# A change to a kernel

A Trainium2 kernel in raw Bass. Each change is traced through the code before it is run; then its result is given, and at the end why.

## The inputs

From the reference program:

~~~python
kernel_name = 'mk_prb_d1_jaxref_r8_ce2649'
_drawn_inputs = setup_inputs
def setup_inputs(seed: int=0):
    np.random.seed(seed)
    _w = jnp.asarray
    def _L0_attn_setup():
        import jax, jax.numpy as jnp
        import numpy as np
        N_HEADS = 16
        D_HEAD = 128
        D_MODEL = 256
        MAXLEN = 256
        key = jax.random.key(seed)
        ks = jax.random.split(key, 9)
        b, t = (2, 256)
        hd = N_HEADS * D_HEAD
        init = 0.02
        return {'x': jax.random.normal(ks[0], (b, t, D_MODEL), dtype=jnp.float32), 'Wq': jax.random.normal(ks[1], (D_MODEL, hd), dtype=jnp.float32) * init, 'bq': jnp.zeros((hd,), dtype=jnp.float32), 'Wk': jax.random.normal(ks[2], (D_MODEL, hd), dtype=jnp.float32) * init, 'bk': jnp.zeros((hd,), dtype=jnp.float32), 'Wv': jax.random.normal(ks[3], (D_MODEL, hd), dtype=jnp.float32) * init, 'bv': jnp.zeros((hd,), dtype=jnp.float32), 'Wo': jax.random.normal(ks[4], (hd, D_MODEL), dtype=jnp.float32) * init, 'bo': jnp.zeros((D_MODEL,), dtype=jnp.float32)}
    _L0_attn_in = _L0_attn_setup()
    def _L0_ffn_setup():
        import jax, jax.numpy as jnp
        import numpy as np
        DIM_IN = 256
        DIM_HIDDEN = 1024
        key = jax.random.key(seed)
        k_x, k_g, k_u, k_d = jax.random.split(key, 4)
        s_in = 1.0 / np.sqrt(DIM_IN)
        s_hid = 1.0 / np.sqrt(DIM_HIDDEN)
        x = jax.random.normal(k_x, (4, 256, DIM_IN), dtype=jnp.float32)
        w_gate = jax.random.uniform(k_g, (DIM_HIDDEN, DIM_IN), jnp.float32, -s_in, s_in)
        w_up = jax.random.uniform(k_u, (DIM_HIDDEN, DIM_IN), jnp.float32, -s_in, s_in)
        w_down = jax.random.uniform(k_d, (DIM_IN, DIM_HIDDEN), jnp.float32, -s_hid, s_hid)
        return {'x': x, 'w_gate': w_gate, 'w_up': w_up, 'w_down': w_down}
    _L0_ffn_in = _L0_ffn_setup()
    _d = {'L0_attn_x': _L0_attn_in['x'], 'L0_attn_Wq': _L0_attn_in['Wq'], 'L0_attn_bq': _L0_attn_in['bq'], 'L0_attn_Wk': _L0_attn_in['Wk'], 'L0_attn_bk': _L0_attn_in['bk'], 'L0_attn_Wv': _L0_attn_in['Wv'], 'L0_attn_bv': _L0_attn_in['bv'], 'L0_attn_Wo': _L0_attn_in['Wo'], 'L0_attn_bo': _L0_attn_in['bo'], 'L0_ffn_w_gate': _L0_ffn_in['w_gate'], 'L0_ffn_w_up': _L0_ffn_in['w_up'], 'L0_ffn_w_down': _L0_ffn_in['w_down']}
    _x0 = _d['L0_attn_x']
    _d['L0_attn_x'] = jax.random.normal(jax.random.fold_in(jax.random.key(seed), 1), (4, 1024, 256), dtype=_x0.dtype)
    del _x0
    return _d
def setup_inputs(seed=0):
    import zlib
    import numpy as np
    out = dict(_drawn_inputs(seed))
    spreads = {'L0_attn_bq': (0.0, 0.8),
     'L0_attn_bk': (0.0, 0.8),
     'L0_attn_bv': (0.0, 0.1),
     'L0_attn_bo': (0.0, 0.1)}
    factors = {'L0_attn_Wq': 8.0, 'L0_attn_Wk': 8.0}
    for name, (base, spread) in spreads.items():
        noise = np.random.default_rng([zlib.crc32(name.encode()), seed]).standard_normal(out[name].shape)
        drawn = base * np.exp(spread * noise) if base else spread * noise
        out[name] = jnp.asarray(drawn.astype(out[name].dtype))
    for name, factor in factors.items():
        out[name] = (out[name] * factor).astype(out[name].dtype)
    return out
~~~

## The kernel

This version passes the check below. Parts that the changes do not touch are left out, as marked.

~~~python
from contextlib import ExitStack
import numpy as np
import concourse.bass as bass
from concourse import mybir
F32 = mybir.dt.float32
F32R = mybir.dt.float32r
ALU = mybir.AluOpType
ACT = mybir.ActivationFunctionType
AX_X = mybir.AxisListType.X
P = 128
B, T, D = 4, 1024, 256
NH, DH = 16, 128
HD = NH * DH
HID = 1024
KT = D // P
BANK = 512
EPS = 1e-5
SCALE = float(np.float32(1.0) / np.sqrt(np.float32(DH)))
MASKED = -1e30
CH = 512
NC = B * T // CH
CT = CH // P
NT = B * T // P
HT = HID // P
NHD = B * NH
NI = T // P
NG = NHD * NI
# ... lines 28 to 37 stand in the diff
HILO = ((0, 0), (0, 1), (1, 0))
T_BANKS = [sum((j + 4) // 4 for j in range(i + 1)) for i in range(NI)]
def t_banks_through(g):
    return T_BANKS[-1] * (g // NI) + T_BANKS[g % NI] if g >= 0 else 0
def pv_parts(g):
    n, i = divmod(g, NI)
    return [(n - back, *PV_AT[i + back * NI]) for back in (1, 0) if i + back * NI in PV_AT and 0 <= n - back < NHD]
# ... lines 45 to 48 left out
def pv_key_tile(n, kt):
    return pv_count(n, max(at for at, (_, k0, k1) in PV_AT.items() if k0 <= kt < k1))
def chunks_done(g):
    return [(n, kc) for n, kc, _, k1 in pv_parts(g) if k1 == VT * (kc + 1)]
def weight_slots(i, bank):
    tiles = list(range(VT * bank, min(VT * (bank + 1), i + 1)))
    return tiles[::-1] if bank else tiles
def score_cols(i):
    L = (i + 1) * P
# ... lines 58 to 91 stand in the diff
            bank[piece] = g % 2 if piece in early[g] and g < NG and g % NI < 4 else "m"
    return before, early, late, order, bank
def plan_splits():
    before = [("Wk", 0), ("Wv", 0), ("Wk", 1)]
    at = {}
    for n in range(NHD):
        r = n % 2
        if n + 2 < NHD:
            at.setdefault((n, 1), []).append(("Wk", n + 2))
        if r == 0 and n // 2 + 1 < NHD // 2:
            at.setdefault((n, 2), []).append(("Wv", n // 2 + 1))
        if r == 1:
            at.setdefault((n, 3), []).append(("Wo", n // 2))
    order = list(before)
    for key in sorted(at):
        order += at[key]
    return before, at, {s: j for j, s in enumerate(order)}
# ... lines 109 to 119 stand in the diff
    hi_count, c = {}, 0
    for piece in pieces:
# ... lines 122 to 127 stand in the diff
    out_rows = out.rearrange("b t d -> (b t) d").rearrange("(n p) d -> p n d", p=P)
    Wq_rows = Wq.rearrange("(k p) n -> p k n", p=P)
    Wk_rows = Wk.rearrange("(k p) n -> p k n", p=P)
    Wv_rows = Wv.rearrange("(k p) n -> p k n", p=P)
    Wo_rows = Wo.rearrange("(h p) n -> p h n", p=P)
    ctx = ExitStack()
    with ctx:
        def sb(name, shape, dt, where=ctx):
            return where.enter_context(nc.sbuf_tensor(name, shape, dt))
        def sb2(name, shape, where=ctx):
            return [sb(f"{name}_{part}", shape, F32R, where) for part in ("hi", "lo")]
        def sem(name):
            return ctx.enter_context(nc.semaphore(name))
        ident = sb("ident", [P, P], F32)
        mask = sb("mask", [P, P], F32)
        bias_rows = sb("bias_rows", [3 * NH, P], F32)
        bias = sb("bias", [P, 3 * NH], F32)
        bqs_sb = sb("bqs_sb", [P, RQ], F32)
        bq_sb, bk_sb, bv_sb = (bias[:, j * NH:(j + 1) * NH] for j in range(3))
        a = ExitStack()
        raw_w = sb("raw_w", [P, 3 * KT * HID], F32, a)
        sil = sb("sil", [P, 2, CH], F32, a)
        y_stage = sb("y_stage", [P, 2, 2, D], F32, a)
        wgT = sb2("wgT", [P, KT, HID], a)
        wuT = sb2("wuT", [P, KT, HID], a)
# ... lines 153 to 159 stand in the diff
        mean_var = sb("mean_var", [P, NT, 2], F32, a)
        var_eps = sb("var_eps", [P, NT], F32, a)
        std = sb("std", [P, NT], F32, a)
        rstd = sb("rstd", [P, NT], F32, a)
        newton = sb("newton", [P, NT], F32, a)
        a.close()
        wg_raw = raw_w[:, 0:KT * HID].rearrange("p (n d) -> p n d", d=D)
# ... lines 167 to 176 stand in the diff
        pT_full = sb2("pT_full", [P, VT, BANK])
        pT_diag = sb2("pT_diag", [P, VT * (VT + 1), P])
# ... lines 179 to 190 stand in the diff
        def pb(name, cols):
            return ctx.enter_context(nc.psum_tensor(name, [P, cols], F32))
        s_ps = [pb("s_ps0", 2 * BANK), pb("s_ps1", 2 * BANK)]
        t_ps = [pb("t_ps0", BANK), pb("t_ps1", BANK)]
        o_ps = pb("o_ps", BANK)
        m_ps = pb("m_ps", BANK)
        s_x = [sem(f"s_x{n}") for n in range(NC)]
        s_wg, s_wu = ([sem(f"s_{w}{half}") for half in range(2)] for w in ("wg", "wu"))
        s_wd, s_wqraw = sem("s_wd"), sem("s_wqraw")
# ... lines 200 to 205 stand in the diff
        s_base = [sem(f"s_base{j}") for j in range(NY)]
        s_out = [sem(f"s_out{j}") for j in range(NY)]
        s_const, s_biasT, s_bcol, s_bqs = sem("s_const"), sem("s_biasT"), sem("s_bcol"), sem("s_bqs")
        s_stat = sem("s_stat")
# ... lines 210 to 212 left out
        s_ta = sem("s_ta")
        s_tahi = sem("s_tahi")
        s_talo = sem("s_talo")
        s_gate, s_up = sem("s_gate"), sem("s_up")
        s_silu, s_h = sem("s_silu"), sem("s_h")
        s_hidhi, s_hid = sem("s_hidhi"), sem("s_hid")
        s_xbo = sem("s_xbo")
        s_down = sem("s_down")
        s_ffn = sem("s_ffn")
        s_wqhi, s_wq = sem("s_wqhi"), sem("s_wq")
# ... lines 223 to 227 left out
        s_norm = sem("s_norm")
        s_t = sem("s_t")
        s_thi, s_tlo = sem("s_thi"), sem("s_tlo")
        s_pv = sem("s_pv")
# ... lines 232 to 242 stand in the diff
        a_first = [("wg", 0, 0), ("wg", 1, 0), ("x", 0, 0), ("x", 0, 1), ("wu", 0, 0), ("wu", 1, 0)]
        a_after = {(0, 0): [("wg", 0, 1), ("wg", 1, 1)], (0, 1): [("wu", 0, 1), ("wu", 1, 1)],
                   (0, 2): [("wd", 0), ("wd", 1)], (0, 4): [("wd", 2), ("wd", 3)]}
        for c in range(NC - 1):
            a_after[c, 3] = [("x", c + 1, kt) for kt in range(KT)]
# ... lines 248 to 253 stand in the diff
            return j - 3 if j < A_WIDE else j - 1
        def a_dst(b, part):
            if b[0] == "x":
                return xnT_a[part][:, b[1] % 2, b[2], :]
            if b[0] == "wd":
                return wdT[part][:, 2 * b[1]:2 * b[1] + 2, :].rearrange("p n d -> p (n d)")
            _, kt, half = b
            return (wgT if b[0] == "wg" else wuT)[part][:, kt, half * BANK:(half + 1) * BANK]
        def pT_written(t, i, bank):
# ... lines 263 to 268 left out
        def pT_read(t, kc, kt):
# ... lines 270 to 272 left out
            first = (VT - 1 - k) * (VT + 1) if kc else k * (VT + 1) + 1 + k
            return t["diag"][:, first:first + VT - k, :].rearrange("p n t -> p (n t)")
        def t_ps_used(tb, i, bank):
            cols = len(weight_slots(i, bank)) * P
            return t_ps[tb % 2][:, 0:cols].rearrange("p (n t) -> p n t", t=P)
        pT = [{"full": pT_full[part], "diag": pT_diag[part]} for part in range(2)]
        def o_slot(n, kc):
            pair = n // 2
            if n % 2 == 0:
                freed_by = ("y", pair - 1, 2 * kc + 1)
                dst = [t[:, kc * BANK:(kc + 1) * BANK] for t in oT_even]
            else:
                freed_by = ("y", pair, 1) if kc else ("y", pair - 1, 3)
                dst = [t[:, :] for t in oT_odd]
# ... lines 287 to 290 left out
        def _(eng):
            def load_x(c):
                eng.dma_start(x_sb[:, c * CT:(c + 1) * CT, :], x_rows[:, c * CT:(c + 1) * CT, :]).then_inc(s_x[c], 16)
            def load_half(raw, w, half, done):
                n = slice(half * HT // 2, (half + 1) * HT // 2)
                eng.dma_start(raw[:, n, :], w.rearrange("(n p) d -> p n d", p=P)[:, n, :]).then_inc(done[half], 16)
            load_x(0)
            for half in range(2):
# ... lines 299 to 310 stand in the diff
                for part in range(2):
                    eng.dma_start(xnT_dram[b, part][:, :, half * CH:(half + 1) * CH],
                                  xnT_a[part][:, c % 2, :, :].bitcast(F32)).then_inc(s_xst[c % 2], 16)
            def store_base(c):
                for d in range(2):
# ... lines 316 to 340 stand in the diff
                    eng.wait_ge(s_split, split_no[("Wk", n - 2)] + 1)
                eng.dma_start(wk_raw[:, n % 2, :, :], Wk_rows[:, :, h * DH:(h + 1) * DH]).then_inc(s_wkraw[n % 2], 16)
            def load_wv(pair):
                h = 2 * pair % NH
                if pair >= 1:
                    eng.wait_ge(s_split, split_no[("Wv", pair - 1)] + 1)
                eng.dma_start(wv_raw[:, :, :], Wv_rows[:, :, h * DH:(h + 2) * DH]).then_inc(s_wvraw, 16)
            def load_wo(pair):
                h = 2 * pair % NH
                if pair >= 1:
                    eng.wait_ge(s_split, split_no[("Wo", pair - 1)] + 1)
                eng.dma_start(wo_raw[:, :, :], Wo_rows[:, h:h + 2, :]).then_inc(s_woraw, 16)
            def load_base(b, j):
                if b >= 1:
                    eng.wait_ge(s_out[j], 16 * b)
                t0 = b * NI + 2 * j
                eng.dma_start(y[:, 2 * j:2 * j + 2, :], base_rows[:, t0:t0 + 2, :]).then_inc(s_base[j], 16)
            def store_out(b, j):
# ... lines 359 to 368 stand in the diff
                load_base(0, j)
            for n in range(NHD):
                b = n // NH
                if n + 2 < NHD:
                    load_wk(n + 2)
                if n % 2 == 0 and n // 2 + 1 < NHD // 2:
# ... lines 375 to 377 left out
                if n % NH == 0 and n:
                    for j in range(NY):
                        store_out(b - 1, j)
                        load_base(b, j)
# ... lines 382 to 387 stand in the diff
                eng.wait_ge(s_out[j], 16 * B)
        @block.gpsimd
        def _(eng):
            eng.memset(ident[:, :], 0.0).then_inc(s_const, 1)
            eng.memset(mask[:, :], 0.0).then_inc(s_const, 1)
            eng.wait_ge(s_const, 2)
            eng.affine_select(out=ident[:, :], in_=ident[:, :], compare_op=ALU.not_equal, fill=1.0,
# ... lines 395 to 398 left out
            def split(dst, src, sem_hi, sem_lo, index):
                count[id(sem_hi)] = count.get(id(sem_hi), 0) + 1
                eng.tensor_scalar(index(dst[0]), src, 1.0, 1.0, ALU.mult, ALU.mult).then_inc(sem_hi, 1)
                eng.wait_ge(sem_hi, count[id(sem_hi)])
                eng.tensor_tensor(index(dst[1]), src, index(dst[0]), ALU.subtract).then_inc(sem_lo, 1)
            for c in range(NC):
                for ht in range(HT):
                    u = c * HT + ht
                    if ht == 0:
                        eng.wait_ge(s_xn, c + 1)
                        eng.wait_ge(s_bo, 16)
# ... lines 410 to 427 stand in the diff
                    eng.wait_ge(s_wkraw[j % 2], 16 * (j // 2 + 1))
                    if j >= 2:
                        eng.wait_ge(s_fill, piece_no[("K", j - 2, 1)] + 1)
                    split(wk, wk_raw[:, j % 2, :, :], s_splithi, s_split, lambda t: t[:, j % 2, :, :])
                elif what == "Wv":
                    eng.wait_ge(s_wvraw, 16 * (j + 1))
                    if j:
                        eng.wait_ge(s_fill, piece_no[("V", j - 1, 3)] + 1)
                    split(wv, wv_raw[:, :, :], s_splithi, s_split, lambda t: t[:, :, :])
                else:
                    eng.wait_ge(s_woraw, 16 * (j + 1))
                    if j:
# ... lines 440 to 450 stand in the diff
            for g in range(NG + 1):
                if g >= 1:
                    j, L = g - 1, ((g - 1) % NI + 1) * P
                    eng.wait_ge(s_inv, j + 1)
                    eng.tensor_scalar(prob[:, j % 3, 0:L], prob[:, j % 3, 0:L], inv_sum[:, j % 4:j % 4 + 1], 1.0,
                                      ALU.mult, ALU.mult).then_inc(s_norm, 1)
                if g == NG:
                    break
# ... lines 459 to 466 left out
        def _(eng):
# ... lines 468 to 471 left out
            def part_hi(b):
                j = a_bank_no[b]
                eng.wait_ge(s_ta, j + 1)
                if b[0] == "x" and b[1] >= 2:
# ... lines 476 to 481 stand in the diff
            for c in range(NC):
                for ht in range(HT):
                    u = c * HT + ht
                    eng.wait_ge(s_gate, u + 1)
                    if u >= 2:
                        eng.wait_ge(s_hid, u - 1)
                    eng.activation(sil[:, u % 2, :], s_ps[u % 2][:, 0:CH], ACT.Silu).then_inc(s_silu, 1)
                    if ht == 1 and c + 1 < len(std_groups):
# ... lines 490 to 500 stand in the diff
                eng.wait_ge(s_yst[slot], 16 * NC)
            def piece_out(piece):
                what, j, m = piece
                ps = piece_ps(piece)
                if what == "y":
                    return
                eng.wait_ge(s_fill, piece_no[piece] + 1)
                if what == "K":
                    if j >= 2 and m == 0:
                        eng.wait_ge(s_qk, NI * (j - 1))
                    h = j % NH
# ... lines 512 to 532 stand in the diff
                j = g - 1
                if 0 <= j < NG:
                    L = (j % NI + 1) * P
                    eng.wait_ge(s_max, j + 1)
                    if j >= 3:
                        eng.wait_ge(s_t, t_banks_through(j - 3))
                    c0, c1 = score_cols(j % NI)
                    eng.activation(prob[:, j % 3, 0:L], s_ps[j % 2][:, c0:c1], ACT.Exp,
                                   bias=neg_max[:, j % 4:j % 4 + 1],
# ... lines 542 to 544 left out
                for n, kc in chunks_done(g):
                    eng.wait_ge(s_pv, pv_chunk(n, kc))
                    dst, freed_by = o_slot(n, kc)
# ... lines 548 to 550 left out
                    eng.activation(dst[0], o_ps[:, :], ACT.Identity, bias=bv_sb[:, h:h + 1]).then_inc(s_ohi, 1)
# ... lines 552 to 564 left out
        def _(eng):
            chain = [0]
            def link(ins):
                chain[0] += 1
                ins.then_inc(s_stat, 1)
                eng.wait_ge(s_stat, chain[0])
            def statistics(c):
                eng.wait_ge(s_x[c], 16)
                for t in range(CT):
                    ins = eng.bn_stats(stats[:, t, :], x_sb[:, c * CT + t, :])
                link(ins)
                for t in range(CT):
                    ins = eng.bn_aggr(mean_var[:, c * CT + t, :], stats[:, t, :])
# ... lines 578 to 591 left out
            def normed(c):
                if c:
                    eng.wait_ge(s_ta, a_bank_no[("x", c - 1, KT - 1)] + 1)
                for j in range(CT):
                    t = c * CT + j
                    ins = eng.tensor_scalar(xn_sb[:, j, :], x_sb[:, t, :], mean_var[:, t, 0:1], rstd[:, t:t + 1],
                                            ALU.subtract, ALU.mult)
                ins.then_inc(s_xn, 1)
            def part_lo(b):
                j = a_bank_no[b]
                eng.wait_ge(s_tahi, j + 1)
                eng.tensor_tensor(a_dst(b, 1), a_ps(j)[:, :], a_dst(b, 0), ALU.subtract).then_inc(s_talo, 1)
            def base_out(c):
                eng.wait_ge(s_xbo, c + 1)
                for d in range(2):
                    eng.wait_ge(s_down, 2 * c + d + 1)
                    if c:
                        eng.wait_ge(s_yst[d], 16 * c)
# ... lines 610 to 615 stand in the diff
            normed(0)
            for b in a_first:
                part_lo(b)
            for c in range(NC):
                for ht in range(HT):
                    u = c * HT + ht
                    if c == 0 and ht == 1:
# ... lines 623 to 629 left out
                    eng.wait_ge(s_up, u + 1)
                    eng.wait_ge(s_silu, u + 1)
                    eng.tensor_tensor(sil[:, u % 2, :], sil[:, u % 2, :], s_ps[u % 2][:, CH:2 * CH], ALU.mult)\
                       .then_inc(s_h, 1)
                    if ht == 1 and c + 1 < len(std_groups):
                        inverse_std(c + 1)
                    if ht == 2 and c + 1 < NC:
# ... lines 637 to 645 stand in the diff
            for slot in range(2):
                eng.wait_ge(s_yst[slot], 16 * NC)
# ... lines 648 to 655 stand in the diff
                    if pair == 0:
                        eng.wait_ge(s_base[m], 16 * (b + 1))
                    if pair:
                        eng.wait_ge(s_pout, out_count[("y", j - 1, m)])
                    rows = y[:, 2 * m:2 * m + 2, :].rearrange("p n d -> p (n d)")
                    eng.tensor_tensor(rows, ps, rows, ALU.add).then_inc(s_pout, 1)
                    return
                eng.wait_ge(s_fillhi, hi_count[piece])
                if what == "K":
                    h, cols = j % NH, slice(m * BANK, (m + 1) * BANK)
                    eng.scalar_tensor_tensor(out=k[1][:, j % 2, cols], in0=ps, scalar=bk_sb[:, h:h + 1],
                                             in1=k[0][:, j % 2, cols], op0=ALU.add, op1=ALU.subtract)\
                       .then_inc(s_pout, 1)
                else:
                    hi, lo = (t[:, j % 2, 2 * m:2 * m + 2, :].rearrange("p n d -> p (n d)") for t in v)
                    eng.tensor_tensor(lo, ps, hi, ALU.subtract).then_inc(s_pout, 1)
            for piece in before:
                piece_out(piece)
            for g in range(LAST + 1):
# ... lines 675 to 690 left out
                for n, kc in chunks_done(g):
                    eng.wait_ge(s_ohi, n * NV + kc + 1)
                    dst, _ = o_slot(n, kc)
                    h = n % NH
                    eng.scalar_tensor_tensor(out=dst[1], in0=o_ps[:, :], scalar=bv_sb[:, h:h + 1], in1=dst[0],
                                             op0=ALU.add, op1=ALU.subtract).then_inc(s_olo, 1)
# ... lines 697 to 699 left out
                if 0 <= j < NG:
                    n, i = divmod(j, NI)
                    for bank in range(i // VT + 1):
# ... lines 703 to 705 left out
                        eng.tensor_tensor(lo, t_ps_used(tb, i, bank), hi, ALU.subtract).then_inc(s_tlo, 1)
        @block.tensor
        def _(eng):
            def product(dst, terms):
                for j, (sta, mov) in enumerate(terms):
                    for s, m in HILO:
                        ins = eng.matmul(dst, sta[s], mov[m], start=(j == 0 and (s, m) == HILO[0]),
                                         stop=(j == len(terms) - 1 and (s, m) == HILO[-1]))
                return ins
            def parts(t, index):
                return [index(t[0]), index(t[1])]
            def transposes(b):
                j = a_bank_no[b]
                if j == 0:
# ... lines 720 to 725 stand in the diff
                    src = [wd_raw[:, dt, ht * P:(ht + 1) * P] for ht in (2 * b[1], 2 * b[1] + 1) for dt in range(KT)]
                else:
                    _, kt, half = b
                    eng.wait_ge((s_wg if b[0] == "wg" else s_wu)[half], 16)
                    raw = wg_raw if b[0] == "wg" else wu_raw
                    src = [raw[:, 4 * half + ht, kt * P:(kt + 1) * P] for ht in range(4)]
                if a_copied_before(j) > 0:
                    eng.wait_ge(s_talo, a_copied_before(j))
                for c, s in enumerate(src):
                    ins = eng.transpose(a_ps(j)[:, c * P:(c + 1) * P], s, ident[:, :])
                ins.then_inc(s_ta, 1)
            def gate_up(c, ht):
                u = c * HT + ht
                if ht == 0:
                    eng.wait_ge(s_talo, a_bank_no[("x", c, KT - 1)] + 1)
                if u >= 2:
                    eng.wait_ge(s_h, u - 1)
                for w, half, done in ((wgT, 0, s_gate), (wuT, 1, s_up)):
                    name = "wg" if w is wgT else "wu"
                    if c == 0 and ht % (HT // 2) == 0:
                        eng.wait_ge(s_talo, a_bank_no[name, KT - 1, 2 * ht // HT] + 1)
                    terms = [(parts(w, lambda t: t[:, kt, ht * P:(ht + 1) * P]),
                              parts(xnT_a, lambda t: t[:, c % 2, kt, :])) for kt in range(KT)]
                    product(s_ps[u % 2][:, half * CH:(half + 1) * CH], terms).then_inc(done, 1)
            def down(c):
                if c == 0:
                    eng.wait_ge(s_talo, a_bank_no[("wd", 3)] + 1)
                eng.wait_ge(s_hid, (c + 1) * HT)
                for d in range(2):
                    if c:
# ... lines 756 to 765 stand in the diff
                for ht in range(HT):
# ... lines 767 to 784 stand in the diff
                    if m % 2 == 0:
                        eng.wait_ge(s_olo, NV * (2 * j + 1) + m // 2 + 1)
                    for t2 in range(2):
                        even = parts(oT_even, lambda t: t[:, (2 * m + t2) * P:(2 * m + t2 + 1) * P])
                        odd = parts(oT_odd, lambda t: t[:, (m % 2 * 2 + t2) * P:(m % 2 * 2 + t2 + 1) * P])
                        terms = [(o, parts(wo, lambda t: t[:, hh, :])) for hh, o in enumerate((even, odd))]
# ... lines 791 to 797 stand in the diff
                if what == "K":
                    if m == 0:
                        eng.wait_ge(s_split, split_no[("Wk", j)] + 1)
# ... lines 801 to 807 stand in the diff
                        st = 2 * m + t2
# ... lines 809 to 823 stand in the diff
                if i == 0:
                    eng.wait_ge(s_pout, out_count[("K", n, 1)])
                if i % 4 == 0:
                    eng.wait_ge(s_q, 2 * n + i // 4 + 1)
                if g >= 2:
# ... lines 829 to 835 stand in the diff
                    if p0 < p1:
                        ki = parts(k, lambda t: t[:, n % 2, p0 - c0:p1 - c0])
                        ins = product(s_ps[g % 2][:, p0:p1], [(qi, ki)])
                ins.then_inc(s_qk, 1)
            def transpose_weights(g):
                i = g % NI
                eng.wait_ge(s_norm, g + 1)
                for bank in range(i // VT + 1):
                    tb = t_banks_through(g - 1) + bank
                    if tb == 0:
                        eng.wait_ge(s_bcol, 1)
                    if tb >= 2:
                        eng.wait_ge(s_tlo, tb - 1)
                    for slot, kt in enumerate(weight_slots(i, bank)):
                        ins = eng.transpose(t_ps[tb % 2][:, slot * P:(slot + 1) * P],
                                            prob[:, g % 3, kt * P:(kt + 1) * P], ident[:, :])
                    ins.then_inc(s_t, 1)
            def weights_times_v(n, kc, k0, k1):
                last = VT * (kc + 1) - 1
                if k0 == 0:
                    eng.wait_ge(s_tlo, t_banks_through(n * NI + last))
                    if n % 2 == 0 and kc == 0:
                        eng.wait_ge(s_pout, out_count[("V", n // 2, 3)])
                    if n or kc:
                        eng.wait_ge(s_olo, n * NV + kc)
                for kt in range(k0, k1):
# ... lines 862 to 864 left out
                    for s, m in HILO:
                        ins = eng.matmul(o_ps[:, c0:BANK], vi[s], pi[m], start=(kt == 0 and (s, m) == HILO[0]),
                                         stop=(kt == last and (s, m) == HILO[-1]))
                ins.then_inc(s_pv, 1)
# ... lines 869 to 896 left out
~~~

## The check

Each version is built for the chip and then run in the instruction-level simulator with its race detector on. The run must end, and the outputs must be finite and agree with the reference within bounds. A version can fail by a data race, a semaphore race, a deadlock, NaN or inf, wrong values, a read of memory that it has not written, or a refusal by the build. The simulator fills memory that was never written with NaN and refuses most reads of bytes that still belong to an earlier tile.

## Change 1, to the kernel above

~~~diff
--- before.py
+++ after.py
@@ -28,10 +28,10 @@
 VT = BANK // P
 NV = NI // VT
 NY = NI // 2
-QC = 2 * P
-GROUP = 4
 QTOK = T // NH
 RQ = T // QTOK
+QH = CH // QTOK
+QB = NC * RQ
 T_LAG = 2
 PV_AT = {7: (0, 0, 1), 8: (0, 1, 4), 11: (1, 0, 2), 12: (1, 2, 4), 13: (1, 4, 8)}
 LAST = NG + NI - 1
@@ -58,34 +58,27 @@
     c0 = 0 if L <= BANK else BANK - L // 2
     return c0, c0 + L
 E, L = 0, 1
-K_AT = [((0, E), (1, E)), ((2, E), (3, E)), ((0, E), (1, E)), ((0, L), (6, E))]
-V_AT = [((6, E),), ((1, E), (6, E), (7, E)), ((4, L), (5, L), (6, E)), ((7, E),)]
-V_AT_BATCH_END = ((5, E), (5, L), (7, E), (8, L))
-Q_AT = ((1, E), (1, L), (2, E), (2, L), (3, E), (3, L), (4, E), (4, L))
+K_AT = [((0, E), (1, E)), ((1, E), (2, E))]
+V_AT = ((3, E), (4, L), (6, E), (7, E))
 Y_AT = ((2, L), (3, L), (7, E), (8, E))
 Y_LAST = (7, L)
 def plan_pieces():
-    before = [("Q", 0, m) for m in range(8)] + [("K", 0, 0), ("K", 0, 1)] + [("V", 0, m) for m in range(4)]
+    before = [("K", 0, 0), ("K", 0, 1)] + [("V", 0, m) for m in range(4)]
     early = {g: [] for g in range(LAST + 1)}
     late = {g: [] for g in range(LAST + 1)}
-    def put(what, j, start, places, first=0):
-        for m, (i, where) in enumerate(places, first):
+    def put(what, j, start, places):
+        for m, (i, where) in enumerate(places):
             (early, late)[where][start + i].append((what, j, m))
     for pair in range(NHD // 2):
         start = (2 * pair + 2) * NI
         put("y", pair, start, Y_AT if start < NG else Y_AT[:3] + (Y_LAST,))
     for n in range(NHD - 1):
-        r, pair, start = n % GROUP, n // 2, n * NI
-        put("K", n + 1, start, K_AT[r])
-        if n % NH == NH - 1:
-            put("V", pair + 1, start, V_AT_BATCH_END)
-        elif n % NH != NH - 2:
-            put("V", pair + 1, start, V_AT[r], len(V_AT[r - 1]) if r % 2 else 0)
-        if r == GROUP - 1:
-            put("Q", n // GROUP + 1, start, Q_AT)
+        put("K", n + 1, n * NI, K_AT[n % 2])
+        if n % 2:
+            put("V", n // 2 + 1, n * NI, V_AT)
     order, bank = list(before), {}
     for j, piece in enumerate(before):
-        bank[piece] = ("m", 0, 1)[j % 3]
+        bank[piece] = (0, 1, "m")[j % 3]
     for g in range(LAST + 1):
         order += early[g] + late[g]
         for piece in early[g] + late[g]:
@@ -109,11 +102,9 @@
 def attention_ffn_block(nc, x, Wq, bq, Wk, bk, Wv, bv, Wo, bo, w_gate, w_up, w_down, out):
     before, early, late, pieces, bank_of = plan_pieces()
     piece_no = {piece: j for j, piece in enumerate(pieces)}
-    out_count, before_in_bank, made, latest = {}, {}, {"Q": 0, "other": 0}, {}
-    for piece in pieces:
-        kind = "Q" if piece[0] == "Q" else "other"
-        made[kind] += 1
-        out_count[piece] = made[kind]
+    out_count, before_in_bank, latest = {}, {}, {}
+    for j, piece in enumerate(pieces):
+        out_count[piece] = j + 1
         before_in_bank[piece] = latest.get(bank_of[piece])
         latest[bank_of[piece]] = piece
     splits_before, splits_at, split_no = plan_splits()
@@ -122,6 +113,7 @@
         c += piece[0] in "KV"
         hi_count[piece] = c
     xnT_dram = nc.dram_tensor("xnT_dram", [B, 2, P, KT, T], F32, kind="Internal").ap()
+    q_dram = nc.dram_tensor("q_dram", [NHD, P, RQ, QTOK], F32, kind="Internal").ap()
     base_dram = nc.dram_tensor("base_dram", [B * T, D], F32, kind="Internal").ap()
     x_rows = x.rearrange("b t d -> (b t) d").rearrange("(n p) d -> p n d", p=P)
     base_rows = base_dram.rearrange("(n p) d -> p n d", p=P)
@@ -153,7 +145,8 @@
         xnT_a = sb2("xnT_a", [P, 2, KT, CH], a)
         wdT = sb2("wdT", [P, HT, D], a)
         x_sb = sb("x_sb", [P, NT, D], F32, a)
-        hid = sb2("hid", [P, 2, HT, CH], a)
+        hid = sb2("hid", [P, HT, CH], a)
+        wq = sb2("wq", [P, KT, HD], a)
         xn_sb = sb("xn_sb", [P, CT, D], F32, a)
         bo_sb = sb("bo_sb", [P, D], F32, a)
         stats = sb("stats", [P, CT, 6], F32, a)
@@ -167,10 +160,16 @@
         wu_raw = raw_w[:, KT * HID:2 * KT * HID].rearrange("p (n d) -> p n d", d=D)
         wd_raw = raw_w[:, 2 * KT * HID:3 * KT * HID].rearrange("p (n h) -> p n h", h=HID)
         wq_raw = raw_w[:, 0:KT * HD].rearrange("p (k n) -> p k n", k=KT)
+        q_stage = raw_w[:, 0:2 * 2 * CH].rearrange("p (b h c r) -> p b h c r", b=2, h=QH, c=2)
         v = sb2("v", [P, 2, NI, 2 * DH])
-        wq = sb2("wq", [P, KT, HD])
         xnT = sb2("xnT", [P, KT, T])
-        qT = sb("qT", [P, GROUP, T], F32)
+        wk_raw = sb("wk_raw", [P, 2, KT, DH], F32)
+        wk = sb2("wk", [P, 2, KT, DH])
+        wv_raw = sb("wv_raw", [P, KT, 2 * DH], F32)
+        wv = sb2("wv", [P, KT, 2 * DH])
+        wo_raw = sb("wo_raw", [P, 2, D], F32)
+        wo = sb2("wo", [P, 2, D])
+        q_raw = sb("q_raw", [P, 2, RQ, QTOK], F32)
         q = sb2("q", [P, 2, BANK])
         k = sb2("k", [P, 2, T])
         prob = sb("prob", [P, 3, T], F32)
@@ -179,12 +178,6 @@
         oT_even = sb2("oT_even", [P, T])
         oT_odd = sb2("oT_odd", [P, BANK])
         y = sb("y", [P, NI, D], F32)
-        wk_raw = sb("wk_raw", [P, 2, KT, DH], F32)
-        wk = sb2("wk", [P, 2, KT, DH])
-        wv_raw = sb("wv_raw", [P, KT, 2 * DH], F32)
-        wv = sb2("wv", [P, KT, 2 * DH])
-        wo_raw = sb("wo_raw", [P, 2, D], F32)
-        wo = sb2("wo", [P, 2, D])
         neg_max = sb("neg_max", [P, 4], F32)
         row_sum = sb("row_sum", [P, 4], F32)
         inv_sum = sb("inv_sum", [P, 4], F32)
@@ -200,6 +193,8 @@
         s_bias, s_bo = sem("s_bias"), sem("s_bo")
         s_xst = [sem("s_xst0"), sem("s_xst1")]
         s_yst = [sem("s_yst0"), sem("s_yst1")]
+        s_qst = [sem("s_qst0"), sem("s_qst1")]
+        s_qload = [sem("s_qload0"), sem("s_qload1")]
         s_xload = [sem("s_xload_hi"), sem("s_xload_lo")]
         s_wkraw = [sem("s_wkraw0"), sem("s_wkraw1")]
         s_wvraw, s_woraw = sem("s_wvraw"), sem("s_woraw")
@@ -232,11 +227,10 @@
         s_ohi, s_olo = sem("s_ohi"), sem("s_olo")
         s_fill = sem("s_fill")
         s_fillhi = sem("s_fillhi")
-        s_qout, s_pout = sem("s_qout"), sem("s_pout")
+        s_pout = sem("s_pout")
+        s_qfill, s_qout = sem("s_qfill"), sem("s_qout")
         s_qhi, s_q = sem("s_qhi"), sem("s_q")
         s_splithi, s_split = sem("s_splithi"), sem("s_split")
-        def piece_sem(piece):
-            return s_qout if piece[0] == "Q" else s_pout
         def piece_ps(piece):
             where = bank_of[piece]
             return m_ps[:, :] if where == "m" else s_ps[where][:, BANK:2 * BANK]
@@ -248,6 +242,9 @@
         a_banks = a_first + [b for key in sorted(a_after) for b in a_after[key]]
         a_bank_no = {b: j for j, b in enumerate(a_banks)}
         A_WIDE = 8
+        BIAS_AT, WQ_AT = 5, 6
+        def q_ps(cb):
+            return t_ps[cb % 2][:, :]
         def a_ps(j):
             return (t_ps[0], t_ps[1], o_ps, m_ps)[j % 4] if j < A_WIDE else t_ps[j % 2]
         def a_copied_before(j):
@@ -299,12 +296,12 @@
                 load_half(wg_raw, w_gate, half, s_wg)
                 load_half(wu_raw, w_up, half, s_wu)
             load_x(1)
+            for j, src in enumerate((bq, bk, bv)):
+                eng.dma_start(bias_rows[j * NH:(j + 1) * NH, :], src.rearrange("(h p) -> h p", p=P)).then_inc(s_bias, 16)
             eng.dma_start(wd_raw, w_down.rearrange("(n p) h -> p n h", p=P)).then_inc(s_wd, 16)
             eng.dma_start(bo_sb[:, :], bo.partition_broadcast(P)).then_inc(s_bo, 16)
             for c in range(2, NC):
                 load_x(c)
-            for j, src in enumerate((bq, bk, bv)):
-                eng.dma_start(bias_rows[j * NH:(j + 1) * NH, :], src.rearrange("(h p) -> h p", p=P)).then_inc(s_bias, 16)
             def store_xnT(c):
                 eng.wait_ge(s_talo, a_bank_no[("x", c, KT - 1)] + 1)
                 b, half = divmod(c, T // CH)
@@ -316,25 +313,25 @@
                     eng.wait_ge(s_ffn, 2 * c + d + 1)
                     t0 = c * CT + 2 * d
                     eng.dma_start(base_rows[:, t0:t0 + 2, :], y_stage[:, d, :, :]).then_inc(s_yst[d], 16)
+            def store_q(c):
+                for c2 in range(RQ // 2):
+                    u = c * RQ // 2 + c2
+                    eng.wait_ge(s_qout, 2 * u + 2)
+                    dst = q_dram[QH * c:QH * (c + 1), :, 2 * c2:2 * c2 + 2, :]
+                    eng.dma_start(dst.rearrange("h p c r -> p h c r"), q_stage[:, u % 2]).then_inc(s_qst[u % 2], 16)
             store_xnT(0)
+            eng.wait_ge(s_ta, a_bank_no[("wu", KT - 1, 1)] + 1)
+            eng.dma_start(wq_raw, Wq_rows).then_inc(s_wqraw, 16)
             for c in range(NC):
                 if c + 1 < NC:
                     store_xnT(c + 1)
-                if c == 0:
-                    eng.wait_ge(s_ta, a_bank_no[("wd", 3)] + 1)
-                    eng.dma_start(wq_raw, Wq_rows).then_inc(s_wqraw, 16)
-                if c >= 1:
-                    store_base(c - 1)
+                if c == NC - 1:
+                    break
+                store_q(c)
+                store_base(c)
             def load_xnT(b):
                 for part in range(2):
                     eng.dma_start(xnT[part][:, :, :].bitcast(F32), xnT_dram[b, part]).then_inc(s_xload[part], 16)
-            eng.wait_ge(s_up, NC * HT)
-            for slot in range(2):
-                eng.wait_ge(s_xst[slot], 32 * (NC // 2))
-            load_xnT(0)
-            store_base(NC - 1)
-            eng.wait_ge(s_down, 2 * NC)
-            eng.wait_ge(s_ffn, 2 * NC)
             def load_wk(n):
                 h = n % NH
                 if n >= 2:
@@ -359,10 +356,25 @@
                 eng.wait_ge(s_pout, out_count[("y", (b + 1) * NH // 2 - 1, j)])
                 t0 = b * NI + 2 * j
                 eng.dma_start(out_rows[:, t0:t0 + 2, :], y[:, 2 * j:2 * j + 2, :]).then_inc(s_out[j], 16)
+            def load_q(n):
+                if n >= 2:
+                    eng.wait_ge(s_q, 2 * (n - 1))
+                eng.dma_start(q_raw[:, n % 2], q_dram[n]).then_inc(s_qload[n % 2], 16)
+            eng.wait_ge(s_up, NC * HT)
+            for slot in range(2):
+                eng.wait_ge(s_xst[slot], 32 * (NC // 2))
+            load_xnT(0)
             load_wk(0)
             load_wv(0)
+            store_q(NC - 1)
+            eng.wait_ge(s_qout, QB)
+            for slot in range(2):
+                eng.wait_ge(s_qst[slot], 4 * QB)
+            load_q(0)
+            load_q(1)
             load_wk(1)
             load_wo(0)
+            store_base(NC - 1)
             for slot in range(2):
                 eng.wait_ge(s_yst[slot], 16 * NC)
             for j in range(NY):
@@ -382,6 +394,8 @@
                 if n % NH == NH - 2 and b + 1 < B:
                     eng.wait_ge(s_fill, piece_no[("K", n + 1, 1)] + 1)
                     load_xnT(b + 1)
+                if n + 2 < NHD:
+                    load_q(n + 2)
             for j in range(NY):
                 store_out(B - 1, j)
             for j in range(NY):
@@ -410,18 +424,11 @@
                         for t in range(c * CT, (c + 1) * CT):
                             ins = eng.tensor_tensor(x_sb[:, t, :], x_sb[:, t, :], bo_sb[:, :], ALU.add)
                         ins.then_inc(s_xbo, 1)
-                        if c >= 2:
-                            eng.wait_ge(s_down, 2 * (c - 1))
+                        if c:
+                            eng.wait_ge(s_down, 2 * c)
                     eng.wait_ge(s_h, u + 1)
-                    split(hid, sil[:, u % 2, :], s_hidhi, s_hid, lambda t: t[:, c % 2, ht, :])
-            eng.wait_ge(s_wqraw, 16)
+                    split(hid, sil[:, u % 2, :], s_hidhi, s_hid, lambda t: t[:, ht, :])
             eng.wait_ge(s_up, NC * HT)
-            for kt in range(KT):
-                for half in range(2):
-                    cols = slice(half * HD // 2, (half + 1) * HD // 2)
-                    split(wq, wq_raw[:, kt, cols], s_wqhi, s_wq, lambda t: t[:, kt, cols])
-            eng.wait_ge(s_down, 2 * NC)
-            eng.wait_ge(s_ffn, 2 * NC)
             def split_weight(which):
                 what, j = which
                 if what == "Wk":
@@ -440,11 +447,13 @@
                         eng.wait_ge(s_fill, piece_no[("y", j - 1, NY - 1)] + 1)
                     split(wo, wo_raw[:, :, :], s_splithi, s_split, lambda t: t[:, :, :])
             def split_q(n, half):
-                if n % GROUP == 0 and half == 0:
-                    eng.wait_ge(s_qout, out_count[("Q", n // GROUP, 7)])
+                if half == 0:
+                    eng.wait_ge(s_qload[n % 2], 16 * (n // 2 + 1))
                 if n:
                     eng.wait_ge(s_qk, NI * (n - 1) + 4 * (half + 1))
-                split(q, qT[:, n % GROUP, half * BANK:(half + 1) * BANK], s_qhi, s_q, lambda t: t[:, half, :])
+                rows = slice(half * QTOK // 2, (half + 1) * QTOK // 2)
+                split(q, q_raw[:, n % 2, :, rows].rearrange("p c r -> p r c"), s_qhi, s_q,
+                      lambda t: t[:, half, :].rearrange("p (r c) -> p r c", c=RQ))
             for which in splits_before:
                 split_weight(which)
             split_q(0, 0)
@@ -476,6 +485,26 @@
                     eng.wait_ge(s_up, (b[1] - 1) * HT)
                     eng.wait_ge(s_xst[b[1] % 2], 32 * (b[1] // 2))
                 eng.activation(a_dst(b, 0), a_ps(j)[:, :], ACT.Copy).then_inc(s_tahi, 1)
+            def bias_columns():
+                eng.wait_ge(s_biasT, 1)
+                eng.activation(bias[:, :], o_ps[:, 0:3 * NH], ACT.Copy).then_inc(s_bcol, 1)
+                eng.wait_ge(s_bcol, 1)
+                eng.activation(bqs_sb[:, :], bq_sb, ACT.Copy, scale=SCALE).then_inc(s_bqs, 1)
+            def wq_hi():
+                eng.wait_ge(s_wqraw, 16)
+                for kt in range(KT):
+                    eng.activation(wq[0][:, kt, :], wq_raw[:, kt, :], ACT.Copy, scale=SCALE).then_inc(s_wqhi, 1)
+            def q_hi(c):
+                if c == 0:
+                    eng.wait_ge(s_bqs, 1)
+                for cb in range(RQ):
+                    j = c * RQ + cb
+                    u = j // 2
+                    eng.wait_ge(s_qfill, j + 1)
+                    if u >= 2 and cb % 2 == 0:
+                        eng.wait_ge(s_qst[u % 2], 16 * (u // 2))
+                    eng.activation(q_stage[:, u % 2, :, cb % 2, :], q_ps(cb).rearrange("p (h r) -> p h r", h=QH),
+                                   ACT.Identity, bias=bqs_sb[:, cb:cb + 1]).then_inc(s_qout, 1)
             roots(0)
             for b in a_first:
                 part_hi(b)
@@ -490,11 +519,11 @@
                         roots(c + 1)
                     for b in a_after.get((c, ht), []):
                         part_hi(b)
-            eng.wait_ge(s_biasT, 1)
-            eng.activation(bias[:, :], t_ps[0][:, 0:3 * NH], ACT.Copy).then_inc(s_bcol, 1)
-            eng.wait_ge(s_bcol, 1)
-            eng.activation(bqs_sb[:, :], bq_sb, ACT.Copy, scale=SCALE).then_inc(s_bqs, 1)
-            eng.wait_ge(s_bqs, 1)
+                    if c == 0 and ht == BIAS_AT:
+                        bias_columns()
+                    if c == 0 and ht == WQ_AT:
+                        wq_hi()
+                q_hi(c)
             eng.wait_ge(s_ffn, 2 * NC)
             eng.wait_ge(s_hid, NC * HT)
             for slot in range(2):
@@ -512,21 +541,10 @@
                     eng.activation(k[0][:, j % 2, m * BANK:(m + 1) * BANK], ps, ACT.Identity,
                                    bias=bk_sb[:, h:h + 1]).then_inc(s_fillhi, 1)
                 elif what == "V":
-                    if j == 0 and m == 0:
-                        eng.wait_ge(s_wq, 4)
                     if j >= 2:
                         eng.wait_ge(s_pv, pv_key_tile(2 * j - 3, 2 * m + 1))
                     eng.activation(v[0][:, j % 2, 2 * m:2 * m + 2, :].rearrange("p n d -> p (n d)"), ps,
                                    ACT.Copy).then_inc(s_fillhi, 1)
-                else:
-                    if j and m == 0:
-                        eng.wait_ge(s_q, 2 * GROUP * j)
-                    for c2 in range(2):
-                        c = 2 * m + c2
-                        dst = qT[:, :, :].rearrange("p h (r c) -> p c h r", c=RQ)[:, c]
-                        src = ps[:, c2 * QC:(c2 + 1) * QC].rearrange("p (h r) -> p h r", h=GROUP)
-                        ins = eng.activation(dst, src, ACT.Identity, bias=bqs_sb[:, c:c + 1], scale=SCALE)
-                    ins.then_inc(s_qout, 1)
             for piece in before:
                 piece_out(piece)
             for g in range(LAST + 1):
@@ -610,6 +628,11 @@
                     t0 = c * CT + 2 * d
                     eng.tensor_tensor(y_stage[:, d, :, :].rearrange("p n d -> p (n d)"), (o_ps, m_ps)[d][:, :],
                                       x_sb[:, t0:t0 + 2, :].rearrange("p n d -> p (n d)"), ALU.add).then_inc(s_ffn, 1)
+            def wq_lo():
+                for kt in range(KT):
+                    eng.wait_ge(s_wqhi, kt + 1)
+                    eng.scalar_tensor_tensor(out=wq[1][:, kt, :], in0=wq_raw[:, kt, :], scalar=SCALE,
+                                             in1=wq[0][:, kt, :], op0=ALU.mult, op1=ALU.subtract).then_inc(s_wq, 1)
             statistics(0)
             plus_eps(0)
             inverse_std(0)
@@ -637,9 +660,9 @@
                         normed(c + 1)
                     for b in a_after.get((c, ht), []):
                         part_lo(b)
-                if c >= 1:
-                    base_out(c - 1)
-            base_out(NC - 1)
+                    if c == 0 and ht == WQ_AT:
+                        wq_lo()
+                base_out(c)
             eng.wait_ge(s_bcol, 1)
             eng.wait_ge(s_const, 4)
             eng.wait_ge(s_hid, NC * HT)
@@ -648,8 +671,6 @@
             def piece_out(piece):
                 what, j, m = piece
                 ps = piece_ps(piece)
-                if what == "Q":
-                    return
                 if what == "y":
                     b, pair = divmod(j, NH // 2)
                     eng.wait_ge(s_fill, piece_no[piece] + 1)
@@ -720,6 +741,8 @@
                     eng.wait_ge(s_const, 3)
                 if b[0] == "x":
                     eng.wait_ge(s_xn, b[1] + 1)
+                    if b[1] >= 2 and b[2] == 0:
+                        eng.wait_ge(s_qout, RQ * (b[1] - 1))
                     src = [xn_sb[:, t, b[2] * P:(b[2] + 1) * P] for t in range(CT)]
                 elif b[0] == "wd":
                     eng.wait_ge(s_wd, 16)
@@ -756,10 +779,26 @@
                         eng.wait_ge(s_ffn, 2 * (c - 1) + d + 1)
                     for t2 in range(2):
                         t = 2 * d + t2
-                        terms = [(parts(hid, lambda h: h[:, c % 2, ht, t * P:(t + 1) * P]),
+                        terms = [(parts(hid, lambda h: h[:, ht, t * P:(t + 1) * P]),
                                   parts(wdT, lambda w: w[:, ht, :])) for ht in range(HT)]
                         ins = product((o_ps, m_ps)[d][:, t2 * D:(t2 + 1) * D], terms)
                     ins.then_inc(s_down, 1)
+            def transpose_bias():
+                eng.wait_ge(s_bias, 48)
+                eng.wait_ge(s_talo, A_WIDE)
+                eng.transpose(o_ps[:, 0:3 * NH], bias_rows[:, :], ident[0:3 * NH, 0:3 * NH]).then_inc(s_biasT, 1)
+            def project_q(c):
+                if c == 0:
+                    eng.wait_ge(s_wq, KT)
+                if c + 1 < NC:
+                    eng.wait_ge(s_talo, a_bank_no[("x", c + 1, KT - 1)] + 1)
+                for cb in range(RQ):
+                    j = c * RQ + cb
+                    if j >= 2:
+                        eng.wait_ge(s_qout, j - 1)
+                    terms = [(parts(wq, lambda t: t[:, kt, cb * P:(cb + 1) * P]),
+                              parts(xnT_a, lambda t: t[:, c % 2, kt, :])) for kt in range(KT)]
+                    product(q_ps(cb), terms).then_inc(s_qfill, 1)
             for b in a_first:
                 transposes(b)
             for c in range(NC):
@@ -767,18 +806,20 @@
                     gate_up(c, ht)
                     for b in a_after.get((c, ht), []):
                         transposes(b)
-                if c >= 1:
-                    down(c - 1)
-            down(NC - 1)
-            eng.wait_ge(s_bias, 48)
-            eng.wait_ge(s_talo, len(a_banks))
-            eng.transpose(t_ps[0][:, 0:3 * NH], bias_rows[:, :], ident[0:3 * NH, 0:3 * NH]).then_inc(s_biasT, 1)
-            eng.wait_ge(s_ffn, 2 * NC)
+                    if c == 0 and ht == BIAS_AT:
+                        transpose_bias()
+                project_q(c)
+                if c == 0:
+                    eng.wait_ge(s_bcol, 1)
+                down(c)
+            eng.wait_ge(s_h, NC * HT)
             def issue_piece(piece):
                 what, j, m = piece
                 ps = piece_ps(piece)
                 if before_in_bank[piece]:
-                    eng.wait_ge(piece_sem(before_in_bank[piece]), out_count[before_in_bank[piece]])
+                    eng.wait_ge(s_pout, out_count[before_in_bank[piece]])
+                elif bank_of[piece] == "m":
+                    eng.wait_ge(s_ffn, 2 * NC)
                 if what == "y":
                     if m == 0:
                         eng.wait_ge(s_split, split_no[("Wo", j)] + 1)
@@ -791,7 +832,7 @@
                         ins = product(ps[:, t2 * D:(t2 + 1) * D], terms)
                     ins.then_inc(s_fill, 1)
                     return
-                heads_per = {"K": 1, "V": 2, "Q": GROUP}[what]
+                heads_per = {"K": 1, "V": 2}[what]
                 if m == 0 and j * heads_per % NH == 0:
                     for part in range(2):
                         eng.wait_ge(s_xload[part], 16 * (j * heads_per // NH + 1))
@@ -801,7 +842,7 @@
                     terms = [(parts(wk, lambda t: t[:, j % 2, kt, :]),
                               parts(xnT, lambda t: t[:, kt, m * BANK:(m + 1) * BANK])) for kt in range(KT)]
                     ins = product(ps, terms)
-                elif what == "V":
+                else:
                     if m == 0:
                         eng.wait_ge(s_split, split_no[("Wv", j)] + 1)
                     for t2 in range(2):
@@ -809,15 +850,6 @@
                         terms = [(parts(xnT, lambda t: t[:, kt, st * P:(st + 1) * P]),
                                   parts(wv, lambda t: t[:, kt, :])) for kt in range(KT)]
                         ins = product(ps[:, t2 * 2 * DH:(t2 + 1) * 2 * DH], terms)
-                else:
-                    if m == 0 and j == 0:
-                        eng.wait_ge(s_wq, 4)
-                    tok = j * GROUP % NH * QTOK
-                    for c2 in range(2):
-                        c = 2 * m + c2
-                        terms = [(parts(wq, lambda t: t[:, kt, c * P:(c + 1) * P]),
-                                  parts(xnT, lambda t: t[:, kt, tok:tok + QC])) for kt in range(KT)]
-                        ins = product(ps[:, c2 * QC:(c2 + 1) * QC], terms)
                 ins.then_inc(s_fill, 1)
             def scores(g):
                 n, i = divmod(g, NI)
@@ -829,7 +861,7 @@
                     eng.wait_ge(s_exp, g - 1)
                 if i in (4, 5):
                     for piece in [p for s in range(i - 4, 4, 2) for p in early[n * NI + s]]:
-                        eng.wait_ge(piece_sem(piece), out_count[piece])
+                        eng.wait_ge(s_pout, out_count[piece])
                 c0, c1 = score_cols(i)
                 qi = parts(q, lambda t: t[:, i // 4, (i % 4) * P:(i % 4 + 1) * P])
                 for p0, p1 in ((c0, min(c1, BANK)), (BANK, c1)):
~~~

### Trace

1. Hunks in order.
 - Constants: QC and GROUP go; `QH = CH // QTOK` (8) and `QB = NC * RQ` (128) come.
 - Plan: Q pieces go; K and V places change; `before` is six pieces on banks 0, 1, m.
 - Counts: a single `out_count` on `s_pout`.
 - DRAM: `q_dram` is added.
 - Phase A: `hid` becomes single-buffered and `wq` moves in.
 - Phase B: the Wk, Wv and Wo buffers and `q_raw` stand before `q`; `qT` goes; `q_stage` aliases `raw_w` in phase A.
 - Semaphores: `s_qst`, `s_qload`, `s_qfill` are added.
 - Sync: bias loads come earlier; `store_q` and `load_q` are added; the waits on `s_down` and `s_ffn` go.
 - GpSimd: the `wq` split and its waits on `s_down` and `s_ffn` go; `split_q` reads `q_raw`.
 - Scalar, Vector, Tensor: the bias transpose, the `wq` split and the Q projection move into phase A.

2. Are Q's values placed right? Chunk c holds 512 tokens, which is 8 heads of 64. `q_hi` writes `q_stage[:, u % 2, :, cb % 2, :]` as head, row. `store_q` sends them to heads 8c to 8c+7, columns 2·c2 and 2·c2+1. `split_q` writes `"p (r c) -> p r c"` with c=16, so half 0 takes rows 0..31, which is 512 elements. The old code placed r and c alike. SCALE is in both `wq` parts and in `bqs_sb`. The layout agrees.

3. Staging counts. `s_qout` for pair u is 2u+2. Slot reuse waits on `16 * (u // 2)`: u=2 waits for 16, u=63 for 496. There are 64 stores, 32 per slot, and 32·16=512=4·QB. Each slot has one store in flight, so no partial count mixes in. `wq_raw` shares these bytes, but `q_hi(0)` follows `s_qfill`, which follows `s_wq` at KT; `wq_lo` has read by then.

4. PSUM in phase A. `project_q(0)` waits for `s_talo` 14, yet wd banks 14 and 15 also use `t_ps`. `gate_up(0, 7)` waits for `s_h` 6, whose Vector op comes after both `part_lo` calls of ht 4, and the Vector queue is strict FIFO. For c≥1, `transposes` wait for `s_qout` 16·c before taking `t_ps` again. The bias transpose takes `o_ps` after `s_talo` 8, and `down(0)` waits for `s_bcol`. These pairs are ordered.

5. Can phase A stop? GpSimd at chunk c waits for `s_down` 2c, and the PE has issued `down(c-1)` before `gate_up(c)`. `project_q(c)` needs `q_hi(c)`, which needs sync's `store_q(c)`; sync's preceding `store_xnT(c+1)` needs only x work done at ht 3. For c=7, `s_up` 64, the loads and then `store_q(7)` follow. No cycle appears.

6. First phase-B pieces. K0 goes to the upper halves of `s_ps0` and `s_ps1`, after `s_h` 64, so `s_up` data has been read. The first piece on m waits for `s_ffn` 16. Scalar and Vector also wait for all `s_yst`; sync waits for every `s_qst` before `store_base(NC - 1)`, so writing `v` over `q_stage` is ordered.

7. Steady plan. At odd n, V(n//2+1) takes the slot last used by head n-2, whose last P·V comes at 8(n-2)+13 = 8n-3, before 8n+3. Early K at i=0 waits for `s_qk` 8n, already issued. At n=14, K 15 is filled before `load_xnT`, and V of pair 7 was filled at n=13. `load_q(n)` waits for `s_q` 2(n-1), so its slot's old head has been split. These hold.

8. Overlay, in KiB from the start of stack `a`. Phase A: raw_w 0-24, sil 24-28, y_stage 28-32, wgT 32-48, wuT 48-64, xnT_a 64-80, wdT 80-96, x_sb 96-128, hid 128-160, wq 160-192. Phase B: v 0-32, xnT 32-48, wk_raw 48-50, wk 50-54, wv_raw 54-56, wv 56-60, wo_raw 60-62, wo 62-66, q_raw 66-74, q hi 74-78, q lo 78-82. So lo half 1 of `q` lies at 80-82, on wdT hi for ht 0 and 1. `y` at 158-166 is loaded after `s_yst`, which closes it.

9. Who orders writes at 80-82 after `down(7)`? The PE issues `project_q(7)` first, then `down(7)`, which reads `wdT` for every ht until its last group. GpSimd once waited for `s_down` 2·NC and `s_ffn` 2·NC; now only `s_up` 64 stays. `load_q(0)` follows `s_qst` 512, and `load_wk(1)` follows it, both before `store_base(NC - 1)`. So `s_qload` and `s_wkraw` prove that the projection ended, and nothing about `down(7)`.

10. `split_q(0, 0)` writes lo half 0 at 78-80, inside `xnT_a`, free by then. `split_q(0, 1)` has no wait of its own: the `s_qload` wait is under `half == 0` and the `s_qk` wait under `if n`. Its call site is among the left-out lines of the GpSimd loop. At g=0 nothing printed holds that loop; from g=1 on, `s_inv` would order it after scores, hence after `down(7)`. The engines run independently, as the Trainium skill's overview says, so only semaphores could close this.

11. Space. Phase A reaches roughly 198 KiB plus about 2 KiB of constants, under the 208 KiB usable on trn2 (the Trainium skill's SBUF page). GpSimd touches no PSUM; the new operands are strided SBUF views with the partition in dim 0.

12. Weighing. The one access that no printed wait covers is the write of `q` lo half 1 over `wdT` while `down(7)` may still read it; removing the GpSimd waits on `s_down` and `s_ffn` exposed it. Whether it fires rests on an unseen call site, so the forecast of a data race is held with moderate confidence; everything else traced closes.

Verdict before the run: it fails with a data race (chance of passing: 47 in 100).

### Result

The version failed with a data race.

~~~text
RaceCondition: Single-core race (core 0)
WRITE(q_lo) without proper synchronization with prior op READ(wdT_hi) which is PE instruction #2396, but this WRITE is only synchronized with PE instructions through #2321.
Prior Instruction I-17588 :  PE Matmult out=[dt.float32@m_ps_set+256:[[512, 128], [1, 256]]] in=[dt.float32r@wdT_hi_set:[[2048, 128], [1, 256]], dt.float32r@hid_lo_set+384:[[4096, 128], [1, 128]]] start_tensor_calc=False stop_tensor_calc=False tile_size=(128, 128) tile_position=(0, 0) 
Current Instruction I-1057 :  PL TensorTensor wait:S[s_qhi]>=2 out=[dt.float32r@q_lo_set+512:[[1024, 128], [1, 512]]] in=[dt.float32@q_raw_set+32:[[2048, 128], [1, 32], [64, 16]], dt.float32r@q_hi_set+512:[[1024, 128], [1, 512]]] op=AluOpType.subtract  update:S[s_q]++1
~~~

## Trying a fix

Steps 9 and 10 found it: I-1057 is `split_q(0, 1)` writing `q_lo` half 1, and I-17588, PE #2396, is `down(7)` reading `wdT_hi`. Pool is ordered only through #2321. The first half-1 split needs a wait for `s_down` 16, since its `s_qload` proof predates `down(7)`.

~~~diff
--- before.py
+++ after.py
@@ -452,4 +452,6 @@
                 if n:
                     eng.wait_ge(s_qk, NI * (n - 1) + 4 * (half + 1))
+                elif half:
+                    eng.wait_ge(s_down, 2 * NC)
                 rows = slice(half * QTOK // 2, (half + 1) * QTOK // 2)
                 split(q, q_raw[:, n % 2, :, rows].rearrange("p c r -> p r c"), s_qhi, s_q,
~~~

`down` raises `s_down` twice per chunk, so 16 comes only after its last group has read `wdT`, and both split writes of half 1 follow that wait. The PE needs no further GpSimd work to get there once `s_hid` is complete, so no cycle is added. Half 0 stays inside `xnT_a`, closed by `s_qload`; `k`, `prob` and `y` follow the waits on `s_ffn` or `s_yst`. The remaining risk is a second fault that the first race hid. Chance of passing: 85 in 100.

The patched version passed the check.

The run confirms that ordering Pool's first half-1 split behind `down(7)` removes the reported race, and no second fault showed; the patched version was not run on a chip. It cures the fault. It gives up one small overlap: the hi write of half 1, at 76-78 KiB in `xnT_a`, needed no such wait. The new layout, Q staging and early projection all stay. The printed lines show no other place to mend.

## Why change 1 failed

The rule, from the Trainium skill's overview page, is that engines synchronise only through semaphores. Before change 1, GpSimd's `eng.wait_ge(s_down, 2 * NC)` and `eng.wait_ge(s_ffn, 2 * NC)` stood before its writes of `q`, which then lay over `x_sb`. The change both moved `q` lo half 1 onto `wdT` hi and dropped these two waits. The numbers in the message put the unprotected read 75 matmuls past the ordered point: 48 for d=0, 24 for d=1 with t2=0, and 3 for ht 0. A chip has the same hazard; damage there was not run.

The trace in hindsight. The forecast was right. Steps 8 and 9 decided it: the byte overlay of `q` lo half 1 on `wdT` hi, and the removed `s_down` and `s_ffn` waits.

Step 10 rested on a left-out line, the call of `split_q(0, 1)`, and said so; I-1057, waiting for `s_qhi` 2, settles that no sufficient wait precedes it. The count also puts PE #2321 at the end of `project_q(7)`, which is the limit that step 9 gave.

The pass of the patched version agrees with the closures in steps 3 to 7, whose lines the patch leaves alone; it proves none of them for a chip.

To carry over. When a change drops waits or moves buffers between two phases whose SBUF buffers share bytes, compute each new buffer's byte range and name, for every old read or write under it, the remaining wait, explicit drain or chain of waits that proves that access finished. A wait that proves an earlier matmul group ended says nothing about the group issued after it.
